# A change to a kernel

A Trainium2 kernel in raw Bass. Each change is traced through the code before it is run; then its result is given, and at the end why.

## The inputs

From the reference program:

~~~python
kernel_name = 'mk_sandwich_d2_jaxref_r8_517e64'
~~~

The reference program's inputs, by name, type and shape:

~~~text
L0_attn_x: float32 [4, 1024, 128]
L0_attn_Wq: float32 [128, 128]
L0_attn_bq: float32 [128]
L0_attn_Wk: float32 [128, 128]
L0_attn_bk: float32 [128]
L0_attn_Wv: float32 [128, 128]
L0_attn_bv: float32 [128]
L0_attn_Wo: float32 [128, 128]
L0_attn_bo: float32 [128]
L0_ffn_Wg: float32 [16, 128]
L0_ffn_W1: float32 [16, 128, 128]
L0_ffn_W2: float32 [16, 64, 128]
L0_ffn_Ws1: float32 [128, 256]
L0_ffn_Ws2: float32 [128, 128]
L1_attn_norm_w: float32 [128]
L1_attn_skip_w: float32 [256, 128]
L1_attn_in_w: float32 [256, 128]
L1_attn_conv_w: float32 [256, 1, 4]
L1_attn_conv_b: float32 [256]
L1_attn_Wd1: float32 [64, 256]
L1_attn_Wd2_w: float32 [256, 64]
L1_attn_Wd2_b: float32 [256]
L1_attn_WB: float32 [16, 256]
L1_attn_WC: float32 [16, 256]
L1_attn_A_log: float32 [256, 16]
L1_attn_W_D: float32 [256]
L1_attn_out_w: float32 [128, 256]
L1_ffn_gate_w: float32 [8, 128]
L1_ffn_w1: float32 [8, 341, 128]
L1_ffn_w2: float32 [8, 341, 128]
L1_ffn_w3: float32 [8, 128, 341]
~~~

## The kernel

This version passes the check below. Parts that the changes do not touch are left out, as marked.

~~~python
from contextlib import ExitStack
import concourse.bass as bass
from concourse import mybir
ALU = mybir.AluOpType
ACT = mybir.ActivationFunctionType
F32 = mybir.dt.float32
BF16 = mybir.dt.bfloat16
F32R = mybir.dt.float32r
AX_X = mybir.AxisListType.X
P = 128
TILES = 32
BATCHES = 4
TB = 8
GT = 4
GROUPS = 8
GW = GT * P
EPS = 1e-5
HEADS, HD = 16, 8
E0, H0 = 16, 64
PAIRS = E0 // 2
BLK0 = PAIRS + 1
E1, H1 = 8, 341
NCH = 3
BLK1 = E1 * NCH
BLKS, EXPERTS, ROWS = (BLK0, BLK1), (E0, E1), (PAIRS, E1)
ROUTING = 20
PIECE = 3
N = 16
DD = 64
TAPS = 4
ARENA = 27800
def wait(eng, sem, value):
    if isinstance(value, int) and value <= 0:
        return
    eng.wait_ge(sem, value)
def wait_alone(eng, carrier, *pairs):
    for sem, value in pairs:
        wait(eng, sem, value)
    carrier()
def pipeline(eng, slots, peel, emit, longest=2):
    for b in range(peel):
        emit(b, lambda s, lag, b=b: b * slots + s >= lag)
    with eng.Fori(peel, BATCHES) as b:
        emit(b, lambda s, lag: True)
    emit(BATCHES, lambda s, lag: s < lag)
    if longest > slots:
        emit(BATCHES + 1, lambda s, lag: s + slots < lag)
def program(nc, A, out, stages=4):
    with ExitStack() as ctx:
        def sb(name, shape, dt=F32):
            return ctx.enter_context(nc.sbuf_tensor(name, shape, dt))
        def sem(name):
            return ctx.enter_context(nc.semaphore(name))
        X = sb("X", [P, TILES, P])
        MV = sb("MV", [P, TILES, 2])
        RS = sb("RS", [P, TILES])
        ident = sb("ident", [P, P])
# ... lines 58 to 75 left out
        wbc = sb("wbc", [P, 2, P])
        pick = sb("pick", [P, 2 * N])
        pickb = sb("pickb", [P, 2 * N], BF16)
        alog = sb("alog", [P, 2, N])
        aneg = sb("aneg", [P, 2, N])
        wdd = sb("wdd", [P, 2])
        wout = sb("wout", [P, 2, P])
        wg1 = sb("wg1", [P, E1])
        pickm = sb("pickm", [P, E0])
        pickmb = sb("pickmb", [P, E0], BF16)
        identb = sb("identb", [P, P], BF16)
        ys = sb("ys", [P, 2, GT, P])
        tmp = sb("tmp", [P, GT, P])
# ... lines 89 to 98 left out
        zs = sb("zs", [P, GT, P])
        def in_place(*tensors):
            with ExitStack() as scope:
                return [scope.enter_context(nc.sbuf_tensor(*t)) for t in tensors]
# ... lines 103 to 123 left out
        BUF = (moe_buffers(0), moe_buffers(1))
        used = [0]
        def carve(*shape):
            n = 1
            for d in shape:
                n *= d
            ap = arena[:, used[0]:used[0] + n]
            used[0] += n
            assert used[0] <= ARENA, used[0]
            names = "abcde"[:len(shape)]
            if len(shape) == 1:
                return ap
            return ap.rearrange("p (" + " ".join(names) + ") -> p " + " ".join(names),
                                **{names[k]: shape[k] for k in range(1, len(shape))})
# ... lines 138 to 154 left out
        mxs = carve(2, 2, GW)
        msk = carve(2, 2, GW)
        md1 = carve(GW)
        mxb = carve(2, GW)
        mab = carve(2, GW)
        mw = carve(2, GW)
        mq = mw
        mdl = carve(2, 2, GW)
# ... lines 163 to 165 left out
        mBs = carve(2, GW)
        mdB = carve(2, 2, GW)
        mdec = carve(4, 2, GW)
        mh = carve(2, 2, GW)
        mhc = carve(N, 2)
        mP = carve(2, 2, GW)
        my = carve(2, GW)
        myg = my
        mr = carve(2, TILES)
        PS = ctx.enter_context(nc.psum_tensor("PS", [P, 8, 512], F32))
        def bank(k, n=512, p=P):
            return PS[0:p, k, 0:n]
        def bank_tiles(k, w=P):
            return PS[:, k, 0:GT * w].rearrange("p (t w) -> p t w", w=w)
        s_x = [sem(f"s_x{b}") for b in range(BATCHES)]
# ... lines 181 to 184 left out
        ep = sem("ep")
        pool_const = sem("pool_const")
        ATT = {n: sem(f"a_{n}") for n in (
# ... lines 188 to 190 left out
        F = [{n: sem(f"f{m}_{n}") for n in (
# ... lines 192 to 197 left out
        MAM = {n: sem(f"m_{n}") for n in (
            "scale_step", "ln_ready", "ln_transposed", "lnT_copied", "in_proj_ready", "in_proj_copied",
            "carry_ready", "conv_step", "skip_ready", "skip_silu_ready", "x_silu_ready", "d1_ready", "d1_copied",
            "bc_ready", "bc_copied", "bc_rest_ready", "bc_part_ready", "d2_ready", "d2_copied", "abs_ready", "exp_ready", "one_plus_exp_ready",
            "log_ready", "correction_ready", "delta_partly_ready", "delta_ready", "delta_x_ready", "b_spread",
            "b_copied", "c_spread", "delta_x_b_ready", "decay_ready", "half_scanned", "state_c_ready",
            "state_added", "y_ready", "gated_ready", "out_proj_ready", "residual_ready", "a_ready", "state_kept")}
        EPN = 4
        def group(T, g):
            return T[:, bass.ds(GT * g, GT)]
        def xt(i):
            return X[:, bass.ds(i, 1), :].rearrange("p a d -> p (a d)")
        def mean(i):
            return MV[:, bass.ds(i, 1), 0:1].rearrange("p a c -> p (a c)")
        def wide(ap, n):
            return ap.rearrange("p (t o) -> p t o", o=1).to_broadcast([P, GT, n])
        carriers = [0, 0]
        def pool_carrier():
            k = carriers[0] = (carriers[0] + 1) % 8
            nc.gpsimd.tensor_tensor(carried[:, k:k + 1], one[:, 0:1], one[:, 0:1], ALU.mult)
        def dve_carrier():
            k = carriers[1] = (carriers[1] + 1) % 8
            nc.vector.memset(carried[:, 8 + k:9 + k], 0.0)
        def pool_x_rstd(pool, st, g):
            n = GROUPS * st + g + 1
            wait(pool, x_stats, n)
            pool.tensor_tensor(vx[:, :], mvx[:, :, 1], eps[:, :], ALU.add).then_inc(vx_ok, 1)
            pool.tensor_copy(group(MV, g), mvx[:, :, :])
            wait_alone(pool, pool_carrier, (vx_ok, n))
            pool.tensor_tensor(group(RS, g), vx[:, :], mhalf[:, :], ALU.pow).then_inc(x_rstd, 1)
        def pool_y_rstd(pool, st, g):
            n = GROUPS * st + g + 1
            wait(pool, y_stats, n)
            pool.tensor_tensor(vy[:, :], mvy[:, :, 1], eps[:, :], ALU.add).then_inc(vy_ok, 1)
            wait(pool, vy_ok, n)
            pool.tensor_tensor(rsy[:, :], vy[:, :], mhalf[:, :], ALU.pow).then_inc(y_rstd, 1)
        def ep_count(st, g, c):
            per = EPN if st < stages - 1 else EPN - 1
            return EPN * GROUPS * st + per * g + c
        def stage_begins(eng, st):
            if st:
                eng.wait_ge(ep, ep_count(st - 1, GROUPS, 0))
        def dve_y_stats(dve, st, g, par):
            wait(dve, ys_ok, GROUPS * st + g + 1)
            wait(dve, y_stats, GROUPS * st + g)
            for t in range(GT):
                i = dve.bn_stats(bny[:, t, :], ys[:, par, t, :])
            i.then_inc(ep, 1)
            wait_alone(dve, dve_carrier, (ep, ep_count(st, g, 1)))
            for t in range(GT):
                i = dve.bn_aggr(mvy[:, t, :], bny[:, t, :])
            i.then_inc(y_stats, 1)
        def dve_x_update(dve, st, g, par):
            wait(dve, y_rstd, GROUPS * st + g + 1)
            for t in range(GT):
                i = dve.tensor_scalar(tmp[:, t, :], ys[:, par, t, :], mvy[:, t, 0:1], rsy[:, t:t + 1],
                                      ALU.subtract, ALU.mult)
            i.then_inc(ep, 1)
            wait(dve, ep, ep_count(st, g, 2))
            dve.tensor_tensor(group(X, g), group(X, g), tmp[:, :, :], ALU.add).then_inc(ep, 1)
        def dve_new_stats(dve, st, g):
            if st < stages - 1:
                dve_x_stats(dve, g, ep, ep_count(st, g, 4), GROUPS * (st + 1) + g, (ep, ep_count(st, g, 3)))
        def dve_x_stats(dve, g, s, n, rstd_before, *before):
            wait_alone(dve, dve_carrier, (x_stats, rstd_before), *before)
            for t in range(GT):
                i = dve.bn_stats(bnx[:, t, :], xt(GT * g + t))
            i.then_inc(s, 1)
            wait_alone(dve, dve_carrier, (s, n), (x_rstd, rstd_before))
            for t in range(GT):
                i = dve.bn_aggr(mvx[:, t, :], bnx[:, t, :])
            i.then_inc(x_stats, 1)
        def dve_ln(dve, dst, i):
            return dve.tensor_scalar(dst, xt(i), mean(i), RS[:, bass.ds(i, 1)], ALU.subtract, ALU.mult)
# ... lines 272 to 278 left out
        def const_wait(eng, st):
            eng.wait_ge(s_c[st], 16 * len(consts[st]))
        def full(t):
            return t[tuple(slice(None) for _ in t.shape)]
# ... lines 283 to 301 left out
        def _(pool):
# ... lines 303 to 329 left out
            def moe(st, m):
                f, B, buf = F[m], BLKS[m], BUF[m]
                def emit(b, ok):
                    for s in range(2):
                        g = 2 * b + s
                        for k in range(B):
                            if ok(s, 1):
                                kk, par = B * (g - 1) + k, (B * (s - 1) + k) % 2
                                wait(pool, f["product_ready"], kk + 1)
                                wait(pool, f["low_ready"], kk - 1)
                                j = k if m == 0 else k // NCH
                                if j < ROWS[m]:
                                    wait(pool, f["row_copied"], ROWS[m] * (g - 1) + j + 1)
                                    w = buf["cwB"][:, j % 2, :]
                                else:
                                    w = one[:, 0:1].to_broadcast([P, GW])
                                pool.tensor_tensor(buf["weighted"][:, par, :], buf["product"][:, par, :], w,
                                                   ALU.mult).then_inc(f["weighted_ready"], 1)
                            if ok(s, 0) and k == 3:
                                wait(pool, f["lnT_copied"], g + 1)
                                wait(pool, f["up_gate_ready"], B * (g - 1))
                                pool.tensor_tensor(buf["z"][:, s % 2, 1, :], buf["zf"][:, :],
                                                   buf["z"][:, s % 2, 0, :].bitcast(F32), ALU.subtract).then_inc(f["low_ln_ready"], 1)
                            if ok(s, 2) and k == 6:
                                pool_y_rstd(pool, st, g - 2)
                            if ok(s, 3) and k == 1 and st < stages - 1:
                                pool_x_rstd(pool, st + 1, g - 3)
                stage_begins(pool, st)
                pipeline(pool, 2, 2, emit, longest=3)
            def mamba_scales():
                pool.wait_ge(x_rstd, GROUPS * 3)
                step = MAM["scale_step"]
                pool.tensor_tensor(mr[:, 0, :], RS[:, :], RS[:, :], ALU.mult).then_inc(step, 1)
                pool.wait_ge(step, 1)
                pool.tensor_tensor(mr[:, 1, :], mr[:, 0, :], MV[:, :, 1], ALU.mult).then_inc(step, 1)
                pool.wait_ge(step, 2)
                pool.tensor_tensor(mr[:, 0, :], mr[:, 1, :], eps[:, 0:1].to_broadcast([P, TILES]), ALU.add).then_inc(step, 1)
                pool.wait_ge(step, 3)
                pool.tensor_tensor(mr[:, 1, :], mr[:, 0, :], mhalf[:, 0:1].to_broadcast([P, TILES]), ALU.pow).then_inc(step, 1)
                pool.wait_ge(step, 4)
                pool.tensor_tensor(mr[:, 0, :], mr[:, 1, :], RS[:, :], ALU.mult).then_inc(step, 1)
            def mamba_prep(s, g, n):
                if n == 1:
                    wait_alone(pool, pool_carrier, (MAM["conv_step"], 6 * g))
                    if s == 0:
                        pool.memset(mxin[:, :, 0:TAPS - 1], 0.0).then_inc(MAM["carry_ready"], 1)
                    else:
                        pool.tensor_copy(mxin[:, :, 0:TAPS - 1], mxin[:, :, GW:GW + TAPS - 1]).then_inc(MAM["carry_ready"], 1)
                if n == 13:
                    wait(pool, MAM["delta_ready"], g + 1)
                    pool.tensor_tensor(mdx[:, s % 2], mdl[:, s % 2], mxs[:, s % 2], ALU.mult).then_inc(MAM["delta_x_ready"], 1)
            def pool_dB(g, par, n):
                kk = N * g + n
                if n == 0:
                    wait(pool, MAM["delta_x_ready"], g + 1)
                wait(pool, MAM["b_copied"], kk + 1)
                wait(pool, MAM["half_scanned"], 2 * (kk - 1))
                pool.tensor_tensor(mdB[:, n % 2], mdx[:, par],
                                   mBs[:, n % 2, :].rearrange("p (o t) -> p o t", o=1).to_broadcast([P, 2, GW]),
                                   ALU.mult).then_inc(MAM["delta_x_b_ready"], 1)
            def keep_state(b, n):
                wait(pool, MAM["half_scanned"], 2 * (N * 2 * b + n + 1))
                pool.tensor_tensor(mhc[:, n, :], mh[:, n % 2, :, GW - 1], one[:, :], ALU.mult).then_inc(MAM["state_kept"], 1)
            def mamba_post(s, g, n):
                if n == 7:
                    pool_y_rstd(pool, 2, g)
                if n == 11 and stages > 3:
                    pool_x_rstd(pool, 3, g)
# ... lines 398 to 419 left out
                pool.tensor_scalar(aneg[:, :, :], aneg[:, :, :], -1.0, None, ALU.mult).then_inc(MAM["a_ready"], 1)
# ... lines 421 to 424 left out
        def _(act):
# ... lines 426 to 454 left out
            def moe(st, m):
                f, B, R, buf = F[m], BLKS[m], ROWS[m], BUF[m]
                def copy_weights(g, par):
                    wait(act, f["weights_transposed"], g + 1)
                    wait(act, f["row_ready"], R * (g - 1))
                    act.activation(buf["cwT"][0:96, par, :], bank(1, GW, 96), ACT.Copy).then_inc(f["weights_copied"], 1)
                def copy_row(g, k, j):
                    wait(act, f["row_ready"], R * g + j + 1)
                    wait(act, f["weighted_ready"], B * g + k - 1 if m == 0 else B * g + k - NCH)
                    act.activation(buf["cwB"][:, j % 2, :], bank(6), ACT.Copy).then_inc(f["row_copied"], 1)
                def prep(s, g, k):
# ... lines 466 to 472 left out
                    if k == (3, 5)[m]:
                        E = EXPERTS[m]
# ... lines 475 to 478 left out
                def post(s, g, k):
                    if k == 3:
                        wait(act, f["block_added"], B * (g + 1))
                        wait(act, f["y_transposed"], g)
                        act.activation(buf["yT"][:, :], bank(7), ACT.Copy).then_inc(f["yT_copied"], 1)
                    if k == 5:
                        wait(act, f["y_transposed"], g + 1)
                        wait(act, ep, ep_count(st, g - 2, 2))
                        act.activation(ys[:, s % 2], bank_tiles(0), ACT.Copy).then_inc(ys_ok, 1)
                def high(kk, par, at):
                    wait(act, f["weighted_ready"], kk + 1)
                    wait(act, f["block_added"], kk - 2)
                    act.activation(buf["a"][:, at, 0, :], buf["weighted"][:, par, :], ACT.Copy).then_inc(f["high_ready"], 1)
# ... lines 492 to 521 left out
            def mamba_decay(g, par, n):
                for h in range(2):
                    wait(act, MAM["delta_ready"], g + 1)
                    wait(act, MAM["half_scanned"], 2 * (N * g + n) - 7 + h)
                    act.activation(mdec[:, n % 4, h, :], mdl[:, par, h, :], ACT.Exp,
                                   scale=aneg[:, h, n:n + 1]).then_inc(MAM["decay_ready"], 1)
            def mamba_B(g, n):
                kk = N * g + n
                wait(act, MAM["b_spread"], kk + 1)
                wait(act, MAM["delta_x_b_ready"], kk - 1)
                act.activation(mBs[:, n % 2, :], bank(3 + 2 * (n % 2)), ACT.Copy).then_inc(MAM["b_copied"], 1)
            def mamba_prep(s, g, n):
                if n == 2:
                    wait(act, MAM["ln_transposed"], g + 1)
                    wait(act, MAM["skip_ready"], 2 * g)
                    act.activation(mxn, bank(6), ACT.Copy, scale=nw[:, 0:1]).then_inc(MAM["lnT_copied"], 1)
                if n in (4, 5):
                    h = n - 4
                    wait(act, MAM["in_proj_ready"], 2 * g + h + 1)
                    wait(act, MAM["carry_ready"], g + 1)
                    act.activation(mxin[:, h, TAPS - 1:TAPS - 1 + GW], bank(6 + h), ACT.Copy)
                    act.activation(mu[:, h, :], bank(6 + h), ACT.Identity, bias=cb[:, h:h + 1],
                                   scale=taps[:, h, TAPS - 1:TAPS]).then_inc(MAM["in_proj_copied"], 1)
                if n == 6:
                    wait(act, MAM["gated_ready"], g - 1)
                    for h in range(2):
                        wait(act, MAM["skip_ready"], 2 * g + h + 1)
                        act.activation(msk[:, s % 2, h, :], bank(6 + h), ACT.Silu).then_inc(MAM["skip_silu_ready"], 1)
                    wait(act, MAM["conv_step"], 6 * g + 6)
                    wait(act, MAM["y_ready"], g - 1)
                    act.activation(mxs[:, s % 2], mu[:, :, :], ACT.Silu).then_inc(MAM["x_silu_ready"], 1)
                if n == 8:
                    wait(act, MAM["d1_ready"], g + 1)
                    wait(act, MAM["d2_ready"], 2 * g)
                    act.activation(md1[0:DD, :], bank(7, GW, DD), ACT.Copy).then_inc(MAM["d1_copied"], 1)
                    wait(act, MAM["bc_ready"], g + 1)
                    wait(act, MAM["bc_part_ready"], 2 * g)
                    wait(act, MAM["state_c_ready"], N * (g - 1))
                    act.activation(mbc[:, :], bank(6), ACT.Copy)
                    act.activation(mparts[:, s % 2, :], bank(6), ACT.Copy).then_inc(MAM["bc_copied"], 1)
                if n == 10:
                    wait(act, MAM["delta_ready"], g)
                    for h in range(2):
                        wait(act, MAM["d2_ready"], 2 * g + h + 1)
                        act.activation(mxb[:, h, :], bank(6 + h), ACT.Identity, bias=bd2[:, h:h + 1]).then_inc(MAM["d2_copied"], 1)
                if n in (10, 12):
                    c, low = (0, 64) if n == 10 else (1, 96)
                    wait(act, MAM["bc_rest_ready"], 2 * g + c + 1)
                    act.activation(mparts[low:P, s % 2, :], mbc[low:P, :], ACT.Copy).then_inc(MAM["bc_part_ready"], 1)
                if n == 10:
                    wait(act, MAM["d2_copied"], 2 * g + 2)
                    act.activation(mab[:, :, :], mxb[:, :, :], ACT.Abs).then_inc(MAM["abs_ready"], 1)
                if n == 11:
                    wait(act, MAM["abs_ready"], g + 1)
                    act.activation(mab[:, :, :], mab[:, :, :], ACT.Exp, scale=-1.0).then_inc(MAM["exp_ready"], 1)
                    wait(act, MAM["exp_ready"], g + 1)
                    act.activation(mw[:, :, :], mab[:, :, :], ACT.Copy, bias=1.0).then_inc(MAM["one_plus_exp_ready"], 1)
                    act.activation(PS[:, 6:8, :], mab[:, :, :], ACT.Ln, bias=one[:, 0:1]).then_inc(MAM["log_ready"], 1)
            def mamba(b, ok):
                for s in range(2):
                    g = 2 * b + s
                    for n in range(N):
                        if ok(s, 1):
                            if n == 0:
                                mamba_decay(g - 1, (s - 1) % 2, 0)
                            if n < N - 1:
                                mamba_B(g - 1, n + 1)
                            for k in (1, 2) if n == 0 else (n + 2,) if n + 2 < N else ():
                                mamba_decay(g - 1, (s - 1) % 2, k)
                        if ok(s, 0):
                            mamba_prep(s, g, n)
                            if n == N - 1:
                                mamba_B(g, 0)
            if stages > 1:
                moe(1, 0)
            if stages > 2:
                const_wait(act, 2)
                act.activation(pickb[:, :], pick[:, :], ACT.Copy)
                act.activation(aneg[:, :, :], alog[:, :, :], ACT.Exp).then_inc(MAM["a_ready"], 1)
                stage_begins(act, 2)
                act.wait_ge(MAM["a_ready"], 2)
                pipeline(act, 2, 2, mamba)
            if stages > 3:
                moe(3, 1)
        @block.vector
        def _(dve):
            def dve_first_stats(g):
                dve.wait_ge(s_x[g // 2], 16)
                dve_x_stats(dve, g, ATT["x_read"], g + 1, g)
            dve_first_stats(0)
            dve_first_stats(1)
            def attention(b, ok):
                for s in range(TB):
                    q = s % 2
                    if ok(s, 0):
                        i = TB * b + s
                        if s % GT == 0:
                            wait(dve, x_rstd, (TB // GT) * b + s // GT + 1)
                        wait(dve, ATT["ln_transposed"], i - 1)
                        dve_ln(dve, az[:, q, :], i).then_inc(ATT["ln_ready"], 1)
                    if ok(s, 1):
                        i = TB * b + s - 1
# ... lines 624 to 626 left out
                        dve.scalar_tensor_tensor(aphi[:, 1 - q, :], bank(1, 2 * P), 0.0, aex[:, 1 - q, :],
                                                 ALU.max, ALU.add).then_inc(ATT["feature_ready"], 1)
                    if ok(s, 2):
                        i = TB * b + s - 2
# ... lines 631 to 665 left out
                def v(ap):
                    return ap[:, :, 0:E]
                def cwp(i):
                    return buf["cwp"][:, :, 32 * i:32 * i + E]
# ... lines 670 to 675 left out
                def step(i):
                    i.then_inc(f["routing_step"], 1)
                    c[0] += 1
                    wait(dve, f["routing_step"], R * g + c[0])
                def largest(sel, j):
                    step(dve.tensor_reduce(r_m, sel, AX_X, ALU.max))
                    step(dve.tensor_tensor(eq, sel, wide(r_m, E), ALU.is_ge))
                    step(dve.tensor_tensor(eq, eq, rank, ALU.mult))
                    step(dve.tensor_reduce(r_m, eq, AX_X, ALU.max))
                    step(dve.tensor_tensor(oh[j], rank, wide(r_m, E), ALU.is_equal))
# ... lines 686 to 717 left out
            def moe(st, m):
                f, B, buf = F[m], BLKS[m], BUF[m]
                part_at = ({2: 0, 4: 1, 5: 2, 7: 3}, {3: 0, 7: 1, 9: 2, 11: 3})[m]
                def low(kk, par, at):
                    wait(dve, f["high_ready"], kk + 1)
                    wait(dve, f["block_added"], kk - 2)
                    dve.tensor_tensor(buf["a"][:, at, 1, :], buf["weighted"][:, par, :],
                                      buf["a"][:, at, 0, :].bitcast(F32), ALU.subtract).then_inc(f["low_ready"], 1)
                def emit(b, ok):
                    for s in range(2):
                        g = 2 * b + s
                        for k in range(B):
                            kk, par = B * (g - 1) + k, (B * (s - 1) + k) % 2
                            if ok(s, 1):
                                wait(dve, f["silu_ready"], kk + 1)
                                wait(dve, f["weighted_ready"], kk - 1)
                                dve.tensor_tensor(buf["product"][:, par, :], bank(2 + par), buf["silu"][:, par, :],
                                                  ALU.mult).then_inc(f["product_ready"], 1)
                            if ok(s, 1) and k > 0 or ok(s, 2) and k == 0:
                                low(kk - 1, 1 - par, (k - 1) % 3)
                            if ok(s, 0) and k == 0:
                                wait(dve, x_rstd, GROUPS * st + g + 1)
                                wait(dve, f["ln_transposed"], g)
                                for t in range(GT):
                                    i = dve_ln(dve, zs[:, t, :], GT * g + t)
                                i.then_inc(f["ln_ready"], 1)
                            if ok(s, 0) and k in part_at:
                                routing(m, s, g, part_at[k])
                            if ok(s, 2) and k == 6:
                                dve_y_stats(dve, st, g - 2, s % 2)
                            if ok(s, 3) and k == 0:
                                dve_x_update(dve, st, g - 3, (s - 1) % 2)
                            if ok(s, 3) and k == 1:
                                dve_new_stats(dve, st, g - 3)
                stage_begins(dve, st)
                const_wait(dve, st)
                dve.memset(buf["cwp"][:, :, :], 0.0)
                if m == 0:
                    dve.tensor_copy(pickmb[:, :], pickm[:, :])
                    dve.tensor_copy(identb[:, :], ident[:, :])
                    dve.tensor_copy(buf["wide"][:, :, :],
                                    pickm[:, :].rearrange("p (e u) -> p e u", u=1).to_broadcast([P, E0, H0]))
                dve.memset(carried[:, 15:16], 0.0).then_inc(f["constants_ready"], 1)
                dve.wait_ge(f["constants_ready"], 1)
                for c in range(B // PIECE):
                    piece = slice(PIECE * c, PIECE * c + PIECE)
                    dve.wait_ge(f["high_weights_ready"], c + 1)
                    dve.tensor_tensor(buf["w"][:, 1, piece], wm[m][:, piece], buf["w"][:, 0, piece].bitcast(F32),
                                      ALU.subtract).then_inc(f["low_weights_ready"], 1)
                pipeline(dve, 2, 2, emit, longest=3)
            def mamba_prep(s, g, n):
                if n == 0:
                    wait(dve, MAM["ln_transposed"], g)
                    for t in range(GT):
                        i = dve.tensor_scalar(zs[:, t, :], xt(GT * g + t), mean(GT * g + t), mr[:, 0, bass.ds(GT * g + t, 1)],
                                              ALU.subtract, ALU.mult)
                    i.then_inc(MAM["ln_ready"], 1)
                if n in (4, 5):
                    h = n - 4
                    wait(dve, MAM["in_proj_copied"], 2 * g + h + 1)
                    for k in range(TAPS - 1):
                        dve.scalar_tensor_tensor(mu[:, h, :], mxin[:, h, k:k + GW], taps[:, h, k:k + 1], mu[:, h, :],
                                                 ALU.mult, ALU.add).then_inc(MAM["conv_step"], 1)
                        if k < TAPS - 2:
                            wait(dve, MAM["conv_step"], 6 * g + 3 * h + k + 1)
                if n in (9, 11):
                    c, low = (0, 64) if n == 9 else (1, 96)
                    wait(dve, MAM["bc_copied"], g + 1)
                    if n == 11:
                        wait(dve, MAM["bc_part_ready"], 2 * g + 1)
                    dve.tensor_tensor(mbc[low:P, :], mbc[low:P, :], mparts[low:P, s % 2, :], ALU.subtract)\
                       .then_inc(MAM["bc_rest_ready"], 1)
                if n == 11:
                    wait(dve, MAM["one_plus_exp_ready"], g + 1)
                    dve.scalar_tensor_tensor(mq[:, :, :], mw[:, :, :], -1.0, mab[:, :, :], ALU.add, ALU.subtract)\
                       .then_inc(MAM["correction_ready"], 1)
                if n == 12:
                    wait(dve, MAM["log_ready"], g + 1)
                    dve.scalar_tensor_tensor(mxb[:, :, :], mxb[:, :, :], 0.0, PS[:, 6:8, :], ALU.max, ALU.add)\
                       .then_inc(MAM["delta_partly_ready"], 1)
                    wait(dve, MAM["delta_partly_ready"], g + 1)
                    wait(dve, MAM["correction_ready"], g + 1)
                    wait(dve, MAM["decay_ready"], 2 * N * (g - 1))
                    dve.tensor_tensor(mdl[:, s % 2], mxb[:, :, :], mq[:, :, :], ALU.subtract).then_inc(MAM["delta_ready"], 1)
            def mamba_post(s, g, n):
                if n == 0:
                    wait(dve, MAM["state_added"], N * g + N)
                    wait(dve, MAM["out_proj_ready"], g)
                    for h in range(2):
                        i = dve.scalar_tensor_tensor(my[:, h, :], mxs[:, s % 2, h, :], wdd[:, h:h + 1], bank(h),
                                                     ALU.mult, ALU.add)
                    i.then_inc(MAM["y_ready"], 1)
                    wait(dve, MAM["y_ready"], g + 1)
                    dve.tensor_tensor(myg[:, :, :], my[:, :, :], msk[:, s % 2], ALU.mult).then_inc(MAM["gated_ready"], 1)
                if n == 2:
                    wait(dve, ep, ep_count(2, g - 1, 2))
                    for t in range(GT):
                        i = dve_ln(dve, ys[:, s % 2, t, :], GT * g + t)
                    i.then_inc(MAM["residual_ready"], 1)
                if n == 3:
                    wait(dve, MAM["residual_ready"], g + 1)
                    wait(dve, MAM["out_proj_ready"], g + 1)
                    dve.tensor_tensor(ys[:, s % 2], bank_tiles(7), ys[:, s % 2], ALU.add).then_inc(ys_ok, 1)
                if n == 6:
                    dve_y_stats(dve, 2, g, s % 2)
                if n == 8:
                    dve_x_update(dve, 2, g, s % 2)
                if n == 10:
                    dve_new_stats(dve, 2, g)
            def mamba(b, ok):
                for s in range(2):
                    g = 2 * b + s
                    for n in range(N):
                        if ok(s, 1):
# ... lines 832 to 834 left out
                            if s == 1:
                                wait(dve, MAM["state_kept"], N * b + n - 1)
                            elif n == 0:
                                wait(dve, MAM["state_kept"], N * b)
                            for h in range(2):
                                wait(dve, MAM["decay_ready"], 2 * kk + h + 1)
                                first = 0.0 if s == 1 else mhc[:, n, h:h + 1]
                                dve.tensor_tensor_scan(mh[:, n % 2, h, :], mdec[:, n % 4, h, :], mdB[:, n % 2, h, :], first,
                                                       ALU.mult, ALU.add).then_inc(MAM["half_scanned"], 1)
                            wait(dve, MAM["half_scanned"], 2 * kk + 2)
                            wait(dve, MAM["c_spread"], kk + 1)
                            wait(dve, MAM["state_added"], kk - 1)
                            dve.tensor_tensor(mP[:, n % 2], mh[:, n % 2],
                                              bank(2 + 2 * (n % 2)).rearrange("p (o t) -> p o t", o=1).to_broadcast([P, 2, GW]),
                                              ALU.mult).then_inc(MAM["state_c_ready"], 1)
                        if ok(s, 2):
                            mamba_post(s, g - 2, n)
                        if ok(s, 0):
                            mamba_prep(s, g, n)
            if stages > 1:
                moe(1, 0)
            if stages > 2:
                stage_begins(dve, 2)
                dve.wait_ge(MAM["scale_step"], 5)
                const_wait(dve, 2)
                pipeline(dve, 2, 2, mamba)
            if stages > 3:
                moe(3, 1)
        @block.tensor
        def _(pe):
            mm = pe.matmul
            def attention(b, ok):
                for s in range(TB):
                    q = s % 2
                    if ok(s, 2):
# ... lines 870 to 881 left out
                        mm(bank(5, P), aphi[:, q, P:2 * P], av[:, q, :], start=(s == 2), stop=True,
                           skip_group_check=True).then_inc(ATT["state_added"], 1)
                    if ok(s, 0):
                        i = TB * b + s
                        wait(pe, ATT["ln_ready"], i + 1)
                        wait(pe, ATT["lnT_copied"], i)
                        wait(pe, ATT["oT_copied"], i - 3)
# ... lines 889 to 921 left out
            def transpose_zs(f, g, k):
                wait(pe, f["ln_ready"], g + 1)
                wait(pe, f["lnT_copied"], g)
                for t in range(GT):
                    r = pe.transpose(PS[:, k, t * P:t * P + P], zs[:, t, :], ident[:, :])
                r.then_inc(f["ln_transposed"], 1)
            def split_product(out, w, x, start, stop):
                mm(out, w[:, 0], x[:, 0], start=start, stop=False)
                mm(out, w[:, 1], x[:, 0], start=False, stop=False)
                return mm(out, w[:, 0], x[:, 1], start=False, stop=stop)
            def moe(st, m):
                f, B, R, buf = F[m], BLKS[m], ROWS[m], BUF[m]
                def transpose_weights(g):
                    wait(pe, f["weights_ready"], g + 1)
                    for t in range(GT):
                        r = mm(PS[0:96, 1, t * P:t * P + P], buf["cwp"][:, t, :], identb[:, :], start=True, stop=True)
                    r.then_inc(f["weights_transposed"], 1)
                def spread_weights(s, g, j):
                    if j == 0:
                        wait(pe, f["weights_copied"], g + 1)
                    wait(pe, f["row_copied"], R * g + j)
                    if m == 0:
                        w = buf["wide"][0:96, 2 * j:2 * j + 2, :].rearrange("p e u -> p (e u)")
                    else:
                        w = pickmb[0:96, j:j + 1].to_broadcast([96, P])
                    mm(bank(6), w, buf["cwT"][0:96, (s - 1) % 2, :], start=True, stop=True).then_inc(f["row_ready"], 1)
# ... lines 948 to 961 left out
                def post(s, g, k, prep):
                    if k == 4:
                        wait(pe, f["yT_copied"], g + 1)
                        wait(pe, f["lnT_copied"], g + 3 if prep else GROUPS)
                        for t in range(GT):
                            r = pe.transpose(PS[:, 0, t * P:t * P + P], buf["yT"][:, t * P:t * P + P], ident[:, :])
                        r.then_inc(f["y_transposed"], 1)
                def down(kk, k, g):
                    wait(pe, f["low_ready"], kk + 1)
                    if k == 0:
                        wait(pe, f["yT_copied"], g)
                    split_product(bank(7), buf["w"][:, :, k, 2, :], buf["a"][:, k % 3],
                                  start=(k == 0), stop=(k == B - 1)).then_inc(f["block_added"], 1)
# ... lines 975 to 1008 left out
            def row(k, par, j):
                return mm(bank(k), pickb[:, j:j + 1].to_broadcast([P, P]), mparts[:, par, :], start=True, stop=True)
            def mamba_B(g, par, n):
                kk = N * g + n
                if n == 0:
                    wait(pe, MAM["bc_part_ready"], 2 * g + 2)
                wait(pe, MAM["b_copied"], kk - 1)
                row(3 + 2 * (n % 2), par, n).then_inc(MAM["b_spread"], 1)
            def add_state(g, n):
                kk = N * g + n
                wait(pe, MAM["state_c_ready"], kk + 1)
                if n == 0:
                    wait(pe, MAM["y_ready"], g)
                for h in range(2):
                    r = mm(bank(h), ident[:, :], mP[:, n % 2, h, :], start=(n == 0), stop=(n == N - 1))
                r.then_inc(MAM["state_added"], 1)
            def mamba_prep(s, g, n):
                par = s % 2
                if n == 1:
                    wait(pe, MAM["delta_partly_ready"], g)
                    transpose_zs(MAM, g, 6)
                if n in (3, 4):
                    h = n - 3
                    wait(pe, MAM["lnT_copied"], g + 1)
                    if h == 1:
                        wait(pe, ys_ok, GROUPS * 2 + g - 1)
                    mm(bank(6 + h), win[:, h * P:h * P + P], mxn, start=True, stop=True).then_inc(MAM["in_proj_ready"], 1)
                if n == 5:
                    for h in range(2):
                        wait(pe, MAM["in_proj_copied"], 2 * g + h + 1)
                        mm(bank(6 + h), wskip[:, h * P:h * P + P], mxn, start=True, stop=True).then_inc(MAM["skip_ready"], 1)
                if n == 7:
                    wait(pe, MAM["x_silu_ready"], g + 1)
                    wait(pe, MAM["skip_silu_ready"], 2 * g + 2)
                    for h in range(2):
                        r = mm(bank(7, GW, DD), wd1[:, h, :], mxs[:, par, h, :], start=(h == 0), stop=(h == 1))
                    r.then_inc(MAM["d1_ready"], 1)
                    for h in range(2):
                        r = mm(bank(6), wbc[:, h, :], mxs[:, par, h, :], start=(h == 0), stop=(h == 1))
                    r.then_inc(MAM["bc_ready"], 1)
                if n == 9:
                    wait(pe, MAM["d1_copied"], g + 1)
                    wait(pe, MAM["bc_copied"], g + 1)
                    for h in range(2):
                        mm(bank(6 + h), wd2[:, h * P:h * P + P], md1[0:DD, :], start=True, stop=True).then_inc(MAM["d2_ready"], 1)
            def mamba_post(s, g, n, prep):
                if n == 2:
                    wait(pe, MAM["gated_ready"], g + 1)
                    wait(pe, MAM["delta_partly_ready"], g + 2 if prep else GROUPS)
                    for t in range(GT):
                        for h in range(2):
                            r = mm(PS[:, 7, t * P:t * P + P], myg[:, h, t * P:t * P + P], wout[:, h, :],
                                   start=(h == 0), stop=(h == 1))
                    r.then_inc(MAM["out_proj_ready"], 1)
            def mamba(b, ok):
                for s in range(2):
                    g = 2 * b + s
                    for n in range(N):
                        if ok(s, 1):
                            kk = N * (g - 1) + n
                            for k in (1, 2) if n == 0 else (n + 2,) if n + 2 < N else ():
                                mamba_B(g - 1, (s - 1) % 2, k)
                            wait(pe, MAM["state_c_ready"], kk - 1)
                            row(2 + 2 * (n % 2), (s - 1) % 2, N + n).then_inc(MAM["c_spread"], 1)
                            if n > 0:
                                add_state(g - 1, n - 1)
                        if ok(s, 0):
                            mamba_prep(s, g, n)
                        if ok(s, 2):
                            mamba_post(s, g - 2, n, ok(s, 0))
                        if ok(s, 0) and n == N - 1:
                            mamba_B(g, s % 2, 0)
                    if ok(s, 1):
                        add_state(g - 1, N - 1)
            if stages > 1:
                moe(1, 0)
            if stages > 2:
                stage_begins(pe, 2)
                pe.wait_ge(MAM["a_ready"], 1)
                pipeline(pe, 2, 2, mamba)
            if stages > 3:
                moe(3, 1)
STAGES = 4
def kernel(**inputs):
    import numpy as np
    import concourse.bacc as bacc
# ... lines 1095 to 1098 left out
    def halves(w):
        return c(w.reshape(2, P, -1).transpose(1, 0, 2))
    def blocks(w1, shared):
        pairs = w1.reshape(PAIRS, 2, P, H0).transpose(2, 0, 1, 3).reshape(P, PAIRS, P)
        return np.concatenate([pairs, shared[:, None, :]], axis=1)
# ... lines 1104 to 1141 left out
    aps = {n: nc.dram_tensor("in_" + n, v.shape, mb.dt.from_np(v.dtype), kind="ExternalInput").ap()
           for n, v in arrays.items()}
    out = nc.dram_tensor("out_x", a["L0_attn_x"].shape, mb.dt.float32, kind="ExternalOutput").ap()
# ... lines 1145 to 1148 left out
~~~

## The check

Each version is built for the chip and then run in the instruction-level simulator with its race detector on. The run must end, and the outputs must be finite and agree with the reference within bounds. A version can fail by a data race, a semaphore race, a deadlock, NaN or inf, wrong values, a read of memory that it has not written, or a refusal by the build. The simulator fills memory that was never written with NaN and refuses most reads of bytes that still belong to an earlier tile. The race detector takes semaphore waits and drains, with what follows from them, as order. Queue order serves between TensorE's matmuls and transposes, except in the row-tile case below; on another engine it does not order a compute instruction's write after an earlier compute instruction's read, whatever the distance. It also counts as data races, when nothing orders them, two engines on one PSUM bank and 32-partition quadrant, reads included; two matmuls from different row tiles of one tiling mode into one bank and quadrant; and two Pool instructions in which different Q7 cores both read or both write the same 16 partitions, the cores being counted from each operand's start partition. A wait on an engine's compute instruction covers its earlier compute instructions. Most reads of SBUF or PSUM bytes last written under another tensor's name are refused, padding included.

## Change 1, to the kernel above

~~~diff
--- before.py
+++ after.py
@@ -28,7 +28,7 @@
 N = 16
 DD = 64
 TAPS = 4
-ARENA = 27800
+ARENA = 27850
 def wait(eng, sem, value):
     if isinstance(value, int) and value <= 0:
         return
@@ -79,6 +79,7 @@
         alog = sb("alog", [P, 2, N])
         aneg = sb("aneg", [P, 2, N])
         wdd = sb("wdd", [P, 2])
+        diag = sb("diag", [P, 2, P])
         wout = sb("wout", [P, 2, P])
         wg1 = sb("wg1", [P, E1])
         pickm = sb("pickm", [P, E0])
@@ -169,9 +170,8 @@
         mh = carve(2, 2, GW)
         mhc = carve(N, 2)
         mP = carve(2, 2, GW)
-        my = carve(2, GW)
-        myg = my
-        mr = carve(2, TILES)
+        myg = carve(2, GW)
+        mr = carve(4, TILES)
         PS = ctx.enter_context(nc.psum_tensor("PS", [P, 8, 512], F32))
         def bank(k, n=512, p=P):
             return PS[0:p, k, 0:n]
@@ -201,7 +201,7 @@
             "bc_ready", "bc_copied", "bc_rest_ready", "bc_part_ready", "d2_ready", "d2_copied", "abs_ready", "exp_ready", "one_plus_exp_ready",
             "log_ready", "correction_ready", "delta_partly_ready", "delta_ready", "delta_x_ready", "b_spread",
             "b_copied", "c_spread", "delta_x_b_ready", "decay_ready", "half_scanned", "state_c_ready",
-            "state_added", "y_ready", "gated_ready", "out_proj_ready", "residual_ready", "a_ready", "state_kept")}
+            "state_added", "gated_ready", "diagonal_ready", "out_proj_ready", "residual_ready", "a_ready", "state_kept")}
         EPN = 4
         def group(T, g):
             return T[:, bass.ds(GT * g, GT)]
@@ -368,6 +368,14 @@
                 pool.tensor_tensor(mr[:, 1, :], mr[:, 0, :], mhalf[:, 0:1].to_broadcast([P, TILES]), ALU.pow).then_inc(step, 1)
                 pool.wait_ge(step, 4)
                 pool.tensor_tensor(mr[:, 0, :], mr[:, 1, :], RS[:, :], ALU.mult).then_inc(step, 1)
+                pool.wait_ge(step, 5)
+                pool.tensor_tensor(mr[:, 1, :], mr[:, 0, :], MV[:, :, 0], ALU.mult).then_inc(step, 1)
+                pool.wait_ge(step, 6)
+                pool.tensor_scalar(mr[:, 2, :], mr[:, 1, :], -1.0, None, ALU.mult).then_inc(step, 1)
+                pool.wait_ge(step, 7)
+                pool.tensor_tensor(mr[:, 1, :], RS[:, :], MV[:, :, 0], ALU.mult).then_inc(step, 1)
+                pool.wait_ge(step, 8)
+                pool.tensor_scalar(mr[:, 3, :], mr[:, 1, :], -1.0, None, ALU.mult).then_inc(step, 1)
             def mamba_prep(s, g, n):
                 if n == 1:
                     wait_alone(pool, pool_carrier, (MAM["conv_step"], 6 * g))
@@ -375,7 +383,12 @@
                         pool.memset(mxin[:, :, 0:TAPS - 1], 0.0).then_inc(MAM["carry_ready"], 1)
                     else:
                         pool.tensor_copy(mxin[:, :, 0:TAPS - 1], mxin[:, :, GW:GW + TAPS - 1]).then_inc(MAM["carry_ready"], 1)
-                if n == 13:
+                if n == 12:
+                    wait(pool, MAM["delta_partly_ready"], g + 1)
+                    wait(pool, MAM["correction_ready"], g + 1)
+                    wait(pool, MAM["decay_ready"], 2 * N * (g - 1))
+                    pool.tensor_tensor(mdl[:, s % 2], mxb[:, :, :], mq[:, :, :], ALU.subtract).then_inc(MAM["delta_ready"], 1)
+                if n == 14:
                     wait(pool, MAM["delta_ready"], g + 1)
                     pool.tensor_tensor(mdx[:, s % 2], mdl[:, s % 2], mxs[:, s % 2], ALU.mult).then_inc(MAM["delta_x_ready"], 1)
             def pool_dB(g, par, n):
@@ -525,12 +538,26 @@
                     wait(act, MAM["half_scanned"], 2 * (N * g + n) - 7 + h)
                     act.activation(mdec[:, n % 4, h, :], mdl[:, par, h, :], ACT.Exp,
                                    scale=aneg[:, h, n:n + 1]).then_inc(MAM["decay_ready"], 1)
+            def act_norm(dst, i, bias, scale):
+                scales = mr[:, scale, bass.ds(i, 1)] if scale is not None else RS[:, bass.ds(i, 1)]
+                return act.activation(dst, xt(i), ACT.Identity, bias=mr[:, bias, bass.ds(i, 1)], scale=scales)
+            def mamba_post(s, g, n):
+                if n == 1:
+                    wait(act, ep, ep_count(2, g - 1, 2))
+                    for t in range(GT):
+                        i = act_norm(ys[:, s % 2, t, :], GT * g + t, 3, None)
+                    i.then_inc(MAM["residual_ready"], 1)
             def mamba_B(g, n):
                 kk = N * g + n
                 wait(act, MAM["b_spread"], kk + 1)
                 wait(act, MAM["delta_x_b_ready"], kk - 1)
                 act.activation(mBs[:, n % 2, :], bank(3 + 2 * (n % 2)), ACT.Copy).then_inc(MAM["b_copied"], 1)
             def mamba_prep(s, g, n):
+                if n == 0:
+                    wait(act, MAM["ln_transposed"], g)
+                    for t in range(GT):
+                        i = act_norm(zs[:, t, :], GT * g + t, 2, 0)
+                    i.then_inc(MAM["ln_ready"], 1)
                 if n == 2:
                     wait(act, MAM["ln_transposed"], g + 1)
                     wait(act, MAM["skip_ready"], 2 * g)
@@ -548,7 +575,7 @@
                         wait(act, MAM["skip_ready"], 2 * g + h + 1)
                         act.activation(msk[:, s % 2, h, :], bank(6 + h), ACT.Silu).then_inc(MAM["skip_silu_ready"], 1)
                     wait(act, MAM["conv_step"], 6 * g + 6)
-                    wait(act, MAM["y_ready"], g - 1)
+                    wait(act, MAM["gated_ready"], g - 1)
                     act.activation(mxs[:, s % 2], mu[:, :, :], ACT.Silu).then_inc(MAM["x_silu_ready"], 1)
                 if n == 8:
                     wait(act, MAM["d1_ready"], g + 1)
@@ -588,6 +615,8 @@
                                 mamba_B(g - 1, n + 1)
                             for k in (1, 2) if n == 0 else (n + 2,) if n + 2 < N else ():
                                 mamba_decay(g - 1, (s - 1) % 2, k)
+                        if ok(s, 2):
+                            mamba_post(s, g - 2, n)
                         if ok(s, 0):
                             mamba_prep(s, g, n)
                             if n == N - 1:
@@ -600,6 +629,7 @@
                 act.activation(aneg[:, :, :], alog[:, :, :], ACT.Exp).then_inc(MAM["a_ready"], 1)
                 stage_begins(act, 2)
                 act.wait_ge(MAM["a_ready"], 2)
+                act.wait_ge(MAM["scale_step"], 9)
                 pipeline(act, 2, 2, mamba)
             if stages > 3:
                 moe(3, 1)
@@ -766,12 +796,6 @@
                                       ALU.subtract).then_inc(f["low_weights_ready"], 1)
                 pipeline(dve, 2, 2, emit, longest=3)
             def mamba_prep(s, g, n):
-                if n == 0:
-                    wait(dve, MAM["ln_transposed"], g)
-                    for t in range(GT):
-                        i = dve.tensor_scalar(zs[:, t, :], xt(GT * g + t), mean(GT * g + t), mr[:, 0, bass.ds(GT * g + t, 1)],
-                                              ALU.subtract, ALU.mult)
-                    i.then_inc(MAM["ln_ready"], 1)
                 if n in (4, 5):
                     h = n - 4
                     wait(dve, MAM["in_proj_copied"], 2 * g + h + 1)
@@ -795,25 +819,11 @@
                     wait(dve, MAM["log_ready"], g + 1)
                     dve.scalar_tensor_tensor(mxb[:, :, :], mxb[:, :, :], 0.0, PS[:, 6:8, :], ALU.max, ALU.add)\
                        .then_inc(MAM["delta_partly_ready"], 1)
-                    wait(dve, MAM["delta_partly_ready"], g + 1)
-                    wait(dve, MAM["correction_ready"], g + 1)
-                    wait(dve, MAM["decay_ready"], 2 * N * (g - 1))
-                    dve.tensor_tensor(mdl[:, s % 2], mxb[:, :, :], mq[:, :, :], ALU.subtract).then_inc(MAM["delta_ready"], 1)
             def mamba_post(s, g, n):
                 if n == 0:
                     wait(dve, MAM["state_added"], N * g + N)
                     wait(dve, MAM["out_proj_ready"], g)
-                    for h in range(2):
-                        i = dve.scalar_tensor_tensor(my[:, h, :], mxs[:, s % 2, h, :], wdd[:, h:h + 1], bank(h),
-                                                     ALU.mult, ALU.add)
-                    i.then_inc(MAM["y_ready"], 1)
-                    wait(dve, MAM["y_ready"], g + 1)
-                    dve.tensor_tensor(myg[:, :, :], my[:, :, :], msk[:, s % 2], ALU.mult).then_inc(MAM["gated_ready"], 1)
-                if n == 2:
-                    wait(dve, ep, ep_count(2, g - 1, 2))
-                    for t in range(GT):
-                        i = dve_ln(dve, ys[:, s % 2, t, :], GT * g + t)
-                    i.then_inc(MAM["residual_ready"], 1)
+                    dve.tensor_tensor(myg[:, :, :], PS[:, 0:2, :], msk[:, s % 2], ALU.mult).then_inc(MAM["gated_ready"], 1)
                 if n == 3:
                     wait(dve, MAM["residual_ready"], g + 1)
                     wait(dve, MAM["out_proj_ready"], g + 1)
@@ -855,8 +865,10 @@
                 moe(1, 0)
             if stages > 2:
                 stage_begins(dve, 2)
-                dve.wait_ge(MAM["scale_step"], 5)
                 const_wait(dve, 2)
+                for h in range(2):
+                    i = dve.tensor_scalar(diag[:, h, :], ident[:, :], wdd[:, h:h + 1], None, ALU.mult)
+                i.then_inc(MAM["diagonal_ready"], 1)
                 pipeline(dve, 2, 2, mamba)
             if stages > 3:
                 moe(3, 1)
@@ -1014,13 +1026,15 @@
                     wait(pe, MAM["bc_part_ready"], 2 * g + 2)
                 wait(pe, MAM["b_copied"], kk - 1)
                 row(3 + 2 * (n % 2), par, n).then_inc(MAM["b_spread"], 1)
-            def add_state(g, n):
+            def add_state(g, par, n):
                 kk = N * g + n
                 wait(pe, MAM["state_c_ready"], kk + 1)
                 if n == 0:
-                    wait(pe, MAM["y_ready"], g)
+                    wait(pe, MAM["gated_ready"], g)
+                    for h in range(2):
+                        mm(bank(h), diag[:, h, :], mxs[:, par, h, :], start=True, stop=False)
                 for h in range(2):
-                    r = mm(bank(h), ident[:, :], mP[:, n % 2, h, :], start=(n == 0), stop=(n == N - 1))
+                    r = mm(bank(h), ident[:, :], mP[:, n % 2, h, :], start=False, stop=(n == N - 1))
                 r.then_inc(MAM["state_added"], 1)
             def mamba_prep(s, g, n):
                 par = s % 2
@@ -1071,7 +1085,7 @@
                             wait(pe, MAM["state_c_ready"], kk - 1)
                             row(2 + 2 * (n % 2), (s - 1) % 2, N + n).then_inc(MAM["c_spread"], 1)
                             if n > 0:
-                                add_state(g - 1, n - 1)
+                                add_state(g - 1, (s - 1) % 2, n - 1)
                         if ok(s, 0):
                             mamba_prep(s, g, n)
                         if ok(s, 2):
@@ -1079,12 +1093,13 @@
                         if ok(s, 0) and n == N - 1:
                             mamba_B(g, s % 2, 0)
                     if ok(s, 1):
-                        add_state(g - 1, N - 1)
+                        add_state(g - 1, (s - 1) % 2, N - 1)
             if stages > 1:
                 moe(1, 0)
             if stages > 2:
                 stage_begins(pe, 2)
                 pe.wait_ge(MAM["a_ready"], 1)
+                pe.wait_ge(MAM["diagonal_ready"], 1)
                 pipeline(pe, 2, 2, mamba)
             if stages > 3:
                 moe(3, 1)
~~~

### Trace

1. Hunks, in order.
   - `ARENA` goes from 27800 to 27850. A new tensor `diag` [128, 2, 128] is added.
   - `my` goes and `myg` gets its own carve of the same size. `mr` grows from 2 to 4 rows of 32.
   - Semaphore `y_ready` goes and `diagonal_ready` comes.
   - Pool: four more `scale_step` instructions. The `mdl` subtraction arrives at n=12, and `mdx` moves from 13 to 14.
   - ACT: `act_norm` writes `ys` (post n=1) and `zs` (prep n=0). The `mxs` write waits on `gated_ready`. Start-up waits for `scale_step` 9.
   - DVE: loses `zs`, `ys` residual, `mdl` and `my`. It gates straight from `PS[:, 0:2, :]` and builds `diag`.
   - PE: `add_state` opens banks 0 and 1 with `diag` times `mxs`. Start-up waits for `diagonal_ready`.

2. Space. `my` to `myg` is neutral and `mr` adds 64 words, while the limit rises by 50. Does `assert used[0] <= ARENA` still hold? The printed carves come to 22112 words before the change; the carve lines 138 to 154 and 163 to 165 are left out, so the total cannot be formed. It holds if at least 14 words were free; nothing printed denies it. SBUF grows by at most 1024 + 200 bytes per partition, which is small.

3. Pool scale chain. Step 5 leaves mr0 = mr1·RS.
   - Step 6 waits 5 and writes mr1 = mr0·mean. The last reader of mr1 was step 5, so it is covered.
   - Step 7 waits 6 and writes mr2 = −mr1.
   - Step 8 waits 7, which covers step 7's read, and writes mr1 = RS·mean.
   - Step 9 waits 8 and writes mr3 = −mr1.

   ACT waits for 9. `act_norm(zs, .., 2, 0)` gives mr0·x − mr0·mean, as before; `act_norm(ys, .., 3, None)` gives RS·x − RS·mean. Both equal the removed forms. Later Pool writes of `MV` and `RS` for stage 3 follow Pool's own wait for 8, which covers step 8, the last read of both here.

4. Legality. `activation` with [P,1] bias and scale is already used with `cb` and `taps`; the Trainium skill allows per-partition pointers for both. `tensor_scalar` on Pool with −1.0 already acts on `aneg`. The new DVE product has one PSUM input and one from SBUF. Pool's new operands are all in SBUF.

5. `zs` on ACT. For g=0 the wait on `ln_transposed` 0 is skipped, but `stage_begins(act, 2)` waits for the last stage-1 `ep`, which follows stage-1 transposes. For g=3, `ln_transposed` >= 3 covers PE's reads of group 2. PE at n=1 waits `ln_ready` g+1, which comes from ACT n=0. Does ACT reach n=0's prep? Before it stand decays 0, 1, 2 and `mamba_B(g-1, 1)`. The last needs `b_spread` N(g-1)+2, given by PE at n=0 before any transpose. No cycle.

6. `ys` on ACT. The wait is `ep_count(2, g-1, 2)`: for g=0, 64−4+2 = 62, already met by the stage-begin 64; for g=1, 64+2 = 66, the update of group 0. For g=7 it is 90. That update ran on DVE a period earlier, at n=8, and covers reads of the other slot too. DVE at n=3 waits `residual_ready` g+1 before adding into `ys`. Could X group g be updated, or RS rewritten, while ACT reads it? The update follows `y_rstd`, `y_stats`, `ys_ok` and so that same `residual_ready`; `pool_x_rstd(3, g)` follows the update's new statistics. Ordered.

7. `mdl` on Pool, RAW. It waits `delta_partly_ready` and `correction_ready` at g+1, so `mxb` and `mq` are finished. WAR by ACT: ACT's next `mxb` write waits `delta_ready` g, now a Pool increment. Its `mw` write is later on ACT's queue under the same wait, and `mab` likewise. DVE's next `mq` write waits on `one_plus_exp_ready`, after that.

   WAR on `mdl` itself: ACT's decays of g−2 are covered by `decay_ready` 2N(g−1); at g=2 that is 32, all of group 0. Pool's own `mdx` read of g−2 needs a completed wait, since queue order does not serve: `pool_dB` at n=0 waits `delta_x_ready` for that group, on Pool itself, earlier. Ordered.

8. Does Pool stall at n=12? `delta_partly_ready` g+1 comes from DVE at n=12, after scan 12 of g−1. That scan needs the product of `pool_dB(g-1, .., 12)`. If Pool issued prep 12 before dB 12 this would lock up. Pool's `mamba` body is left out, so its order is not visible. ACT and DVE place the lag-1 work before prep in each n, and PE does likewise. With dB first, DVE needs ACT's log at n=11, whose preceding decay 13 needs scans up to about 10: available. The move of `mdx` to n=14 still precedes the next group's dB 0.

9. PE with `mxs` and `diag`. `diag[:, h]` is `ident` scaled by `wdd[:, h]` per partition, a diagonal matrix; times `mxs[h]` it gives D·x. DVE builds it after `const_wait(dve, 2)`, and the increment on the second instruction covers the first. PE waits `diagonal_ready` 1 before its pipeline.

   `mxs` was written before `x_silu_ready` g+1, which PE waited for at n=7 of the group's own period. Each bank gets one `start=True`, then the 16 state products with `start=False`. By the Trainium skill's accumulation rule, `first_mm` clears that bank's bits and the later ones add. Banks 0 and 1 are separate, so neither clears the other.

10. Reuse of banks 0 and 1. For g=1, n=0, PE waits `gated_ready` 1, the DVE read of group 0. For g=0 it needs none within this stage; older users are behind `stage_begins(pe, 2)`. DVE's read waits `state_added` N·g+N (16 for g=0, 128 for g=7), after all products. DVE reaches gating at n=0 following scan 0, and PE's `add_state` n=0 stands at its n=1, so no cycle forms.

11. `mxs` overwrite. ACT for g waits `gated_ready` g−1, that is gating of g−2. This follows `state_added` of g−2, hence the `diag` product; `mdx` of g−2 is earlier through dB, scans and `state_c_ready`. `msk` is protected by its unchanged `gated_ready` wait.

12. Removed DVE waits. The `scale_step` wait guarded `mr`, which DVE no longer reads. The `delta_partly_ready`, `correction_ready` and `decay_ready` waits moved with `mdl`. The `y_ready` self-wait served `my`, which is gone; `myg` is written once, after `out_proj_ready` g, covering PE's reads of g−1 and the previous write. No printed wait on `y_ready` remains.

13. Weighing. No definite fault is met. The riskiest new access is Pool's `mdl` write, closed by `decay_ready` and the `delta_x_ready` wait in `pool_dB`. What remains is the unseen Pool order at n=12 and the unseen arena words. The forecast is a pass.

Verdict before the run: it passes the check (chance of passing: 84 in 100).

### Result

The version passed the check.

## Why change 1 passed

A near version failed with a data race:

~~~text
RaceCondition: Single-core race (core 0)
READ(wdd) without proper synchronization with prior op WRITE(wdd) that updates s_c2 to 112, but this READ only waited on s_c2 >= 0. The prior op is SDMA packets on HWDGE queue of SP (qSPDynamicHW) engines 0,1,2,3,4,5,6,7,8,9,10,11,12,13,14,15 (#21 on engine 0).
Prior Instruction I-73 :  SP DMACopy out=[dt.float32@wdd_set:[[2, 128], [1, 2]]] in=[dt.float32@in_wdd_set:[[2, 128], [1, 2]]] queue=qSPDynamicHW mode=Copy oob_is_err=True cce_op=AluOpType.bypass single_packet=False ant_dge_precooked=True  update:S[s_c2]+=16
[cut]
~~~

From that version to this one:

~~~diff
--- before.py
+++ after.py
@@ -866,8 +866,8 @@
             if stages > 2:
                 stage_begins(dve, 2)
+                const_wait(dve, 2)
                 for h in range(2):
                     i = dve.tensor_scalar(diag[:, h, :], ident[:, :], wdd[:, h:h + 1], None, ALU.mult)
                 i.then_inc(MAM["diagonal_ready"], 1)
-                const_wait(dve, 2)
                 pipeline(dve, 2, 2, mamba)
             if stages > 3:
~~~

The change makes DVE read `wdd` earlier than before: `dve.tensor_scalar(diag[:, h, :], ident[:, :], wdd[:, h:h + 1], None, ALU.mult)` runs ahead of the pipeline. The old read, in the removed `scalar_tensor_tensor` that wrote `my`, stood inside the pipeline, and `const_wait(dve, 2)` before it covered it. What keeps the new read right is that `const_wait(dve, 2)` still precedes it.

The near version put that line after the two `tensor_scalar` instructions. Its message names the pair: the DMA I-73 writes `wdd` and brings `s_c2` to 112, seven increments of 16, while the read had waited only for `s_c2 >= 0`. `stage_begins(dve, 2)` waits on `ep`, which does not order that DMA. The rule, that a DMA's data is ready behind its completion semaphore, is in the Trainium skill's DMA page.

Behind it, `pe.wait_ge(MAM["diagonal_ready"], 1)` keeps PE from reading `diag` early. The moved `mdl` subtraction kept all three of its waits, and each `diag` product opens its own bank with `start=True`.

The pass is a simulator result; the chip was not run.

The trace in hindsight. Step 9 decided the point that the near version broke: it placed the building of `diag` after `const_wait(dve, 2)` and PE behind `diagonal_ready`. Step 13 named the `mdl` write as the riskiest instead; that write is sound too.

Steps 2 and 8 rested on left-out lines, the other arena carves and Pool's `mamba` body. The pass settles both for the simulator: the arena assertion held, and Pool did not lock at n=12.

To carry over. When a per-iteration read of a DMA-loaded constant is moved into set-up code before a pipeline, check that the wait on that constant's DMA semaphore comes before the new first read on the reading engine.
